# A change to a kernel

A Trainium2 kernel in Tile for eight cores. Each change is traced through the code before it is run; then its result is given, and at the end why.

## The reference

~~~python
import numpy as np
import jax
import jax.numpy as jnp
def _softmax(x, axis=-1):
    return jax.nn.softmax(x, axis=axis)
def _gelu(x):
    return jax.nn.gelu(x, approximate=True)
def _silu(x):
    return jax.nn.silu(x)
def _sigmoid(x):
    return jax.nn.sigmoid(x)
def _layernorm(x, axis=-1, eps=1e-05):
    m = jnp.mean(x, axis=axis, keepdims=True)
    v = jnp.var(x, axis=axis, keepdims=True)
    return (x - m) / jnp.sqrt(v + eps)
def _scatter_add(tgt, idx, src, axis=0):
    return tgt.at[idx].add(src)
def _segment_sum(src, seg, n):
    return jax.ops.segment_sum(src, seg, n)
kernel_name = 'mk_flamingo_gated_d1_seqx_r8_808dc8'
def setup_float32(seed: int=0):
    np.random.seed(seed)
    _w = jnp.asarray
    def _rec_inputs():
        import jax
        import jax.numpy as jnp
        _rk = jax.random.key(0)
        x = 7.22e-05 + 1 * jax.random.normal(jax.random.fold_in(_rk, 1), (2, 512, 128), jnp.float32)
        _lenS = 512 - jax.random.randint(jax.random.fold_in(_rk, 7), (2,), 0, max(1, 512 // 4) + 1, jnp.int32)
        _lenS2 = 32 - jax.random.randint(jax.random.fold_in(_rk, 8), (2,), 0, max(1, 32 // 4) + 1, jnp.int32)
        _ctx_1024P = jax.random.normal(jax.random.fold_in(_rk, 11), (2, 16, 128), jnp.float32)
        _ctx_1024c = jax.random.dirichlet(jax.random.fold_in(_rk, 511), 0.3 * jnp.ones((16,), jnp.float32), (2, 32))
        _ctx_1024t = jnp.einsum('bsk,bkd->bsd', _ctx_1024c, _ctx_1024P)
        _ctx_1024t = _ctx_1024t * jax.lax.rsqrt(jnp.mean(jnp.square(_ctx_1024t)) + 1e-12) * 0.953939
        ctx_1024 = 4.13588e-05 + 0.999923 * (_ctx_1024t + 0.3 * jax.random.normal(jax.random.fold_in(_rk, 611), (2, 32, 128), jnp.float32))
        _g = jax.random.normal(jax.random.fold_in(_rk, 9001), (2, 1), jnp.float32)
        _g = jnp.sign(_g) * jnp.maximum(jnp.abs(_g), 1.0) + (_g == 0) * 1.0
        g_xattn = _g[0]
        g_ffn = _g[1]
        return (x, ctx_1024, g_xattn, g_ffn)
    x, ctx_1024, g_xattn, g_ffn = _rec_inputs()
    def _L0_xattn_setup():
        import jax, jax.numpy as jnp
        import numpy as np
        EMBED = 128
        HEADS = 16
        HEAD_DIM = EMBED // HEADS
        key = jax.random.key(0)
        ks = jax.random.split(key, 10)
        B, N, M = (4, 256, 256)
        s = 1.0 / np.sqrt(EMBED)
        return {'xq': jax.random.normal(ks[0], (B, N, EMBED), jnp.float32), 'xk': jax.random.normal(ks[1], (B, M, EMBED), jnp.float32), 'xv': jax.random.normal(ks[2], (B, M, EMBED), jnp.float32), 'Wq': jax.random.normal(ks[3], (EMBED, EMBED), jnp.float32) * s, 'bq': jnp.zeros((EMBED,), jnp.float32), 'Wk': jax.random.normal(ks[4], (EMBED, EMBED), jnp.float32) * s, 'bk': jnp.zeros((EMBED,), jnp.float32), 'Wv': jax.random.normal(ks[5], (EMBED, EMBED), jnp.float32) * s, 'bv': jnp.zeros((EMBED,), jnp.float32), 'Wo': jax.random.normal(ks[6], (EMBED, EMBED), jnp.float32) * s}
    _L0_xattn_all = _L0_xattn_setup()
    _L0_xattn_in = {k: v for k, v in _L0_xattn_all.items() if k in ('Wq', 'bq', 'Wk', 'bk', 'Wv', 'bv', 'Wo')}
    del _L0_xattn_all
    def _L0_ffn_setup():
        import jax, jax.numpy as jnp
        import numpy as np
        HIDDEN = 128
        INTER = 512
        N_EXPERTS = 8
        TOP_K = 2
        INIT_STD = 0.02
        key = jax.random.key(0)
        ks = jax.random.split(key, 6)
        x = jax.random.normal(ks[0], (2, 128, HIDDEN), dtype=jnp.float32)
        Wg = jax.random.normal(ks[1], (N_EXPERTS, HIDDEN), dtype=jnp.float32) * INIT_STD
        W1 = jax.random.normal(ks[2], (N_EXPERTS, HIDDEN, INTER), dtype=jnp.float32) * INIT_STD
        b1 = jnp.zeros((N_EXPERTS, INTER), dtype=jnp.float32)
        W2 = jax.random.normal(ks[3], (N_EXPERTS, INTER, HIDDEN), dtype=jnp.float32) * INIT_STD
        b2 = jnp.zeros((N_EXPERTS, HIDDEN), dtype=jnp.float32)
        return {'x': x, 'Wg': Wg, 'W1': W1, 'b1': b1, 'W2': W2, 'b2': b2}
    _L0_ffn_all = _L0_ffn_setup()
    _L0_ffn_in = {k: v for k, v in _L0_ffn_all.items() if k in ('Wg', 'W1', 'b1', 'W2', 'b2')}
    del _L0_ffn_all
    return {'x': x, 'ctx_1024': ctx_1024, 'g_xattn': g_xattn, 'g_ffn': g_ffn, 'L0_xattn_Wq': _L0_xattn_in['Wq'], 'L0_xattn_bq': _L0_xattn_in['bq'], 'L0_xattn_Wk': _L0_xattn_in['Wk'], 'L0_xattn_bk': _L0_xattn_in['bk'], 'L0_xattn_Wv': _L0_xattn_in['Wv'], 'L0_xattn_bv': _L0_xattn_in['bv'], 'L0_xattn_Wo': _L0_xattn_in['Wo'], 'L0_ffn_Wg': _L0_ffn_in['Wg'], 'L0_ffn_W1': _L0_ffn_in['W1'], 'L0_ffn_b1': _L0_ffn_in['b1'], 'L0_ffn_W2': _L0_ffn_in['W2'], 'L0_ffn_b2': _L0_ffn_in['b2']}
def reference_float32(x, ctx_1024, g_xattn, g_ffn, L0_xattn_Wq, L0_xattn_bq, L0_xattn_Wk, L0_xattn_bk, L0_xattn_Wv, L0_xattn_bv, L0_xattn_Wo, L0_ffn_Wg, L0_ffn_W1, L0_ffn_b1, L0_ffn_W2, L0_ffn_b2):
    import jax
    import jax.numpy as jnp
    def _L0_xattn_ref(xq, xk, xv, Wq, bq, Wk, bk, Wv, bv, Wo):
        import jax, jax.numpy as jnp
        import numpy as np
        EMBED = 128
        HEADS = 16
        HEAD_DIM = EMBED // HEADS
        B, N, _ = xq.shape
        M = xk.shape[1]
        scale = HEAD_DIM ** (-0.5)
        q = (xq @ Wq.T + bq).reshape(B, N, HEADS, HEAD_DIM).transpose(0, 2, 1, 3)
        k = (xk @ Wk.T + bk).reshape(B, M, HEADS, HEAD_DIM).transpose(0, 2, 1, 3)
        v = (xv @ Wv.T + bv).reshape(B, M, HEADS, HEAD_DIM).transpose(0, 2, 1, 3)
        scores = jnp.einsum('bhnd,bhmd->bhnm', q, k) * scale
        weights = jax.nn.softmax(scores, axis=-1)
        out = jnp.einsum('bhnm,bhmd->bhnd', weights, v)
        out = out.transpose(0, 2, 1, 3).reshape(B, N, EMBED)
        return out @ Wo.T
    def _L0_ffn_ref(x, Wg, W1, b1, W2, b2):
        import jax, jax.numpy as jnp
        import numpy as np
        HIDDEN = 128
        INTER = 512
        N_EXPERTS = 8
        TOP_K = 2
        INIT_STD = 0.02
        orig_shape = x.shape
        xt = x.reshape(-1, HIDDEN)
        T = xt.shape[0]
        logits = xt @ Wg.T
        topk_logits, topk_idx = jax.lax.top_k(logits, TOP_K)
        w = jax.nn.softmax(topk_logits, axis=-1)
        rows = jnp.arange(T)[:, None]
        gates = jnp.zeros((T, N_EXPERTS), xt.dtype).at[rows, topk_idx].add(w)
        h = jnp.einsum('th,ehi->tei', xt, W1) + b1
        h = jax.nn.gelu(h, approximate=False)
        o = jnp.einsum('tei,eih->teh', h, W2) + b2
        y = jnp.einsum('te,teh->th', gates, o)
        return y.reshape(orig_shape)
    x = x + jnp.tanh(g_xattn[0]) * _L0_xattn_ref(_layernorm(x, axis=-1), ctx_1024, ctx_1024, L0_xattn_Wq, L0_xattn_bq, L0_xattn_Wk, L0_xattn_bk, L0_xattn_Wv, L0_xattn_bv, L0_xattn_Wo)
    x = x + jnp.tanh(g_ffn[0]) * _L0_ffn_ref(_layernorm(x, axis=-1), L0_ffn_Wg, L0_ffn_W1, L0_ffn_b1, L0_ffn_W2, L0_ffn_b2)
    return x
_drawn_inputs = setup_float32
def setup_float32(seed=0):
    import zlib
    import numpy as np
    out = dict(_drawn_inputs(seed))
    spreads = {'L0_xattn_bq': (0.0, 0.347),
     'L0_xattn_bk': (0.0, 0.8),
     'L0_xattn_bv': (0.0, 0.1),
     'L0_ffn_b1': (0.0, 0.562),
     'L0_ffn_b2': (0.0, 0.1)}
    factors = {}
    for name, (base, spread) in spreads.items():
        noise = np.random.default_rng([zlib.crc32(name.encode()), seed]).standard_normal(out[name].shape)
        drawn = base * np.exp(spread * noise) if base else spread * noise
        out[name] = jnp.asarray(drawn.astype(out[name].dtype))
    for name, factor in factors.items():
        out[name] = (out[name] * factor).astype(out[name].dtype)
    return out
def setup_inputs():
    return {k: jnp.asarray(v).astype(jnp.bfloat16) for k, v in setup_float32(0).items()}
def reference(**inputs):
    out = reference_float32(**{k: v.astype(jnp.float32) for k, v in inputs.items()})
    return jax.tree.map(lambda v: v.astype(jnp.bfloat16), out)
~~~

## The kernel

This version passes the check below.

~~~python
import numpy as np
import ml_dtypes
from concourse import mybir
import concourse.bass as bass
BF = mybir.dt.bfloat16
F32 = mybir.dt.float32
U32 = mybir.dt.uint32
ACT = mybir.ActivationFunctionType
ALU = mybir.AluOpType
AX = mybir.AxisListType
ENG = mybir.EngineType
def input_shard_spec():
    return {
        "x": (("core_a",), ("core_b", "hbm"), None),
        "ctx_1024": (("core_a",), None, None),
    }
def kernel(tc, ins, outs):
    with tc.sbuf_pool(name="sb", bufs=1) as sb, tc.psum_pool(name="ps", bufs=1) as ps:
        body(tc, ins, outs, sb, ps)
def body(tc, ins, outs, sb, ps):
    nc = tc.nc
    out = outs[0]
    x, ctx = ins["x"], ins["ctx_1024"]
    Wq, Wk, Wv, Wo = (ins["L0_xattn_" + n] for n in ("Wq", "Wk", "Wv", "Wo"))
    bq, bk, bv = (ins["L0_xattn_" + n] for n in ("bq", "bk", "bv"))
    Wg, W1, b1, W2, b2 = (ins["L0_ffn_" + n] for n in ("Wg", "W1", "b1", "W2", "b2"))
    V, A, P, T, SY = nc.vector, nc.scalar, nc.gpsimd, nc.tensor, nc.sync
    every = sb.tile([128, 1024], BF, name="every")
    with tc.manual_schedule(engines={ENG.PE, ENG.Activation, ENG.DVE, ENG.Pool, ENG.SP}):
        def S(shape, dt, name):
            return sb.tile(shape, dt, name=name)
        def bank(n, dt, name):
            return ps.tile([128, 512 if dt == F32 else 1024], dt, name=name, offset=2048 * n)
        def mm(o, l, r, start, stop):
            return T.matmul(o, l, r, start=start, stop=stop, skip_group_check=True)
        x_sb = S([128, 128], BF, "x_sb")
        ctx_sb = S([128, 128], BF, "ctx_sb")
        wk_sb, wq_sb, wv_sb, wo_sb = (S([128, 128], BF, n) for n in ("wk_sb", "wq_sb", "wv_sb", "wo_sb"))
        bkc, bvc = (S([128, 1], BF, n) for n in ("bkc", "bvc"))
        bqB = S([128, 128], BF, "bqB")
        gc = S([128, 2], BF, "gc")
        BR = S([128, 512], BF, "BR")
        wg_sb = S([128, 128], BF, "wg_sb")
        b2_sb = S([128, 128], BF, "b2_sb")
        w1_sb = S([128, 8, 512], BF, "w1_sb")
        w2_sb = S([128, 8, 4, 128], BF, "w2_sb")
        dummy = S([128, 512], BF, "dummy")
        ident = S([128, 128], BF, "ident")
        mask16 = S([128, 16], BF, "mask16")
        em = S([128, 4, 16], BF, "em")
        ones = S([128, 128], BF, "ones")
        eps = S([128, 1], F32, "eps")
        A.preload_act_table_set("natural_log_exp_and_others")
        V.memset(dummy[:], 0.0)
        V.memset(ident[:], 0.0)
        V.memset(mask16[:], 1.0)
        V.memset(em[:], 1.0)
        V.memset(eps[:], 1e-5)
        V.memset(ctx_sb[32:64, :], 0.0)
        V.memset(ctx_sb[64:128, :], 0.0)
        V.memset(BR[:], 0.0)
        V.memset(wg_sb[:], 0.0)
        V.memset(b2_sb[:], 0.0)
        V.memset(ones[:], 1.0)
        SY.dma_start(out=x_sb[:], in_=x[0])
        SY.dma_start(out=wk_sb[:], in_=Wk[:, :])
        SY.dma_start(out=wq_sb[:], in_=Wq[:, :])
        SY.dma_start(out=ctx_sb[0:32, :], in_=ctx[0])
        SY.dma_start(out=bkc[:], in_=bk[:].unsqueeze(1))
        SY.dma_start(out=bqB[:], in_=bq[:].unsqueeze(0).to_broadcast([128, 128]))
        SY.dma_start(out=wv_sb[:], in_=Wv[:, :])
        SY.dma_start(out=BR[0:8, :], in_=b1[:, :])
        SY.dma_start(out=gc[:, 0:1], in_=ins["g_xattn"][:].unsqueeze(0).to_broadcast([128, 1]))
        SY.dma_start(out=wo_sb[:], in_=Wo[:, :])
        SY.dma_start(out=bvc[:], in_=bv[:].unsqueeze(1))
        SY.dma_start(out=wg_sb[0:8, :], in_=Wg[:, :])
        SY.dma_start(out=gc[:, 1:2], in_=ins["g_ffn"][:].unsqueeze(0).to_broadcast([128, 1]))
        for e in range(0, 8, 2):
            SY.dma_start(out=w1_sb[:, e:e + 2, :], in_=W1[e:e + 2].rearrange("e h i -> h e i"))
        SY.dma_start(out=b2_sb[0:8, :], in_=b2[:, :])
        for e in range(0, 8, 2):
            SY.dma_start(out=w2_sb[:, e:e + 2], in_=W2[e:e + 2].rearrange("e (p c) h -> p e c h", c=4))
        P.affine_select(out=ident[:], in_=ident[:], compare_op=ALU.not_equal, fill=1.0, base=0,
                        pattern=[[-1, 128]], channel_multiplier=1)
        P.affine_select(out=mask16[:], in_=mask16[:], compare_op=ALU.is_ge, fill=0.0, base=0,
                        pattern=[[-8, 16]], channel_multiplier=1)
        P.affine_select(out=mask16[:], in_=mask16[:], compare_op=ALU.is_ge, fill=0.0, base=7,
                        pattern=[[8, 16]], channel_multiplier=-1)
        kmask = S([128, 16, 32], BF, "kmask")
        P.tensor_copy(kmask[:], mask16[:].unsqueeze(2).to_broadcast([128, 16, 32]))
        P.affine_select(out=em[:], in_=em[:], compare_op=ALU.is_ge, fill=0.0, base=0,
                        pattern=[[128, 4], [-32, 16]], channel_multiplier=1)
        P.affine_select(out=em[:], in_=em[:], compare_op=ALU.is_ge, fill=0.0, base=31,
                        pattern=[[-128, 4], [32, 16]], channel_multiplier=-1)
        ef = S([128, 4, 16, 8], BF, "ef")
        for j in range(4):
            P.tensor_copy(ef[:, j], em[:, j].unsqueeze(2).to_broadcast([128, 16, 8]))
        cent = S([128, 128], BF, "cent")
        P.tensor_scalar(cent[:], ident[:], -1.0 / 128, None, op0=ALU.add)
        iota = S([128, 8], F32, "iota")
        P.iota(iota[:], pattern=[[1, 8]], base=0, channel_multiplier=0, allow_small_or_imprecise_dtypes=True)
        wb = bank(5, F32, "wb")
        def warm(k, n=512):
            for _ in range(k):
                mm(wb[:, 0:n], dummy[:, 0:128], dummy[:, 0:n], True, True)
        def sel(r, n):
            return ident[:, r:r + 1].to_broadcast([128, n])
        b1v = BR[:].rearrange("e (p c) -> e p c", c=4)
        hp = {}
        hbank = (5, 6, 7, 2, 3, 0, 1, 4)
        def prefill(e):
            hp[e] = bank(hbank[e], F32, "hp%d" % e)
            for c in range(4):
                mm(hp[e][:, 128 * c:128 * c + 128], b1v[:, :, c], sel(e, 128), c == 0, False)
        warm(4)
        warm(2, 128)
        st1 = S([128, 6], F32, "st1")
        V.bn_stats(st1[:], x_sb[:])
        mv1 = S([128, 2], F32, "mv1")
        V.bn_aggr(mv1[:], st1[:])
        ln1, r1, s1 = (S([128, 1], F32, n) for n in ("ln1", "r1", "s1"))
        A.activation(ln1[:], mv1[:, 1:2], ACT.Ln, bias=eps[:])
        A.activation(r1[:], ln1[:], ACT.Exp, scale=-0.5)
        A.activation(s1[:], ln1[:], ACT.Exp, scale=0.5)
        xc = S([128, 128], BF, "xc")
        V.tensor_scalar(xc[:], x_sb[:], mv1[:, 0:1], None, op0=ALU.subtract)
        t0 = bank(0, BF, "t0")
        T.transpose(t0[:, 0:128], wk_sb[:], ident[:])
        wkT = S([128, 128], BF, "wkT")
        A.copy(wkT[:], t0[:, 0:128])
        warm(2, 128)
        t2 = bank(2, BF, "t2")
        T.transpose(t2[:, 0:128], wq_sb[:], ident[:])
        t3 = bank(1, BF, "t3")
        T.transpose(t3[:, 0:128], xc[:], ident[:])
        wqT = S([128, 128], BF, "wqT")
        A.copy(wqT[:], t2[:, 0:128])
        t1 = bank(3, BF, "t1")
        T.transpose(t1[:, 0:128], ctx_sb[:], ident[:])
        dg1 = S([128, 128], BF, "dg1")
        V.tensor_scalar(dg1[:], ident[:], r1[:], None, op0=ALU.mult)
        xcT = S([128, 128], BF, "xcT")
        V.tensor_copy(xcT[:], t3[:, 0:128])
        ctxT = S([128, 4, 32], BF, "ctxT")
        V.tensor_copy(ctxT[:], t1[:, 0:32].unsqueeze(1).to_broadcast([128, 4, 32]))
        dgs = S([128, 128], BF, "dgs")
        V.tensor_scalar(dgs[:], ident[:], s1[:], None, op0=ALU.mult)
        rb = bank(4, F32, "rb")
        mm(rb[:, 0:128], ones[:], dg1[:], True, True)
        q0 = bank(0, F32, "q0")
        mm(q0[:, 0:128], wqT[:], xcT[:], True, False)
        kt = bank(1, F32, "kt")
        mm(kt[:, 0:32], wkT[:], ctxT[:, 0], True, True)
        ktb = S([128, 32], BF, "ktb")
        A.activation(ktb[:], kt[:, 0:32], ACT.Identity, bias=bkc[:])
        mm(q0[:, 0:128], bqB[:], dgs[:], False, True)
        rbs = S([128, 128], F32, "rbs")
        V.tensor_copy(rbs[:], rb[:, 0:128])
        qT = S([128, 128], BF, "qT")
        V.tensor_tensor(qT[:], q0[:, 0:128], rbs[:], op=ALU.mult)
        KB = S([128, 16, 32], BF, "KB")
        for i in range(2):
            V.tensor_tensor(KB[:, 8 * i:8 * i + 8], ktb[:].unsqueeze(1).to_broadcast([128, 8, 32]),
                            kmask[:, 8 * i:8 * i + 8], op=ALU.mult)
        KBf = KB[:].rearrange("p h m -> p (h m)")
        xtp = bank(7, BF, "xtp")
        T.transpose(xtp[:, 0:128], x_sb[:], ident[:])
        t5 = bank(5, BF, "t5")
        T.transpose(t5[:, 0:128], wv_sb[:], ident[:])
        wvT = S([128, 128], BF, "wvT")
        A.copy(wvT[:], t5[:, 0:128])
        sA, sB = bank(2, F32, "sA"), bank(3, F32, "sB")
        sTA, sTB = bank(1, F32, "sTA"), bank(4, F32, "sTB")
        nm = S([128, 16], BF, "nm")
        nmx = S([128, 16, 32], BF, "nmx")
        nmxf = nmx[:].rearrange("p h m -> p (h m)")
        pT = S([128, 512], BF, "pT")
        for i, s in enumerate((sA, sB)):
            mm(s[:, 0:256], qT[:], KBf[:, 256 * i:256 * i + 256], True, True)
            V.tensor_reduce(nm[:, 8 * i:8 * i + 8], s[:, 0:256].rearrange("p (h m) -> p h m", h=8), AX.X, ALU.max,
                            negate=True)
            A.copy(nmx[:, 8 * i:8 * i + 8], nm[:, 8 * i:8 * i + 8].unsqueeze(2).to_broadcast([128, 8, 32]))
        for i, s in enumerate((sTA, sTB)):
            for j in range(2):
                k = 256 * i + 128 * j
                mm(s[:, 128 * j:128 * j + 128], KBf[:, k:k + 128], qT[:], j == 0, False)
        v4 = bank(6, F32, "v4")
        mm(v4[:, 0:128], ctxT[:].rearrange("p j m -> p (j m)"), wvT[:], True, True)
        wop = bank(5, F32, "wop")
        mm(wop[:, 0:128], wo_sb[:], cent[:], True, True)
        mm(wop[:, 128:256], wo_sb[:], ident[:], False, True)
        for i, s in enumerate((sTA, sTB)):
            for j in range(2):
                k = 256 * i + 128 * j
                mm(s[:, 128 * j:128 * j + 128], nmxf[:, k:k + 128], ident[:], False, j == 1)
            A.activation(pT[:, 256 * i:256 * i + 256], s[:, 0:256], ACT.Exp, scale=8 ** -0.5)
        tg = S([128, 2], F32, "tg")
        A.activation(tg[:], gc[:], ACT.Exp, scale=2.0)
        v4b = S([128, 128], BF, "v4b")
        V.tensor_copy(v4b[:], v4[:, 0:128])
        VB = S([128, 4, 128], BF, "VB")
        V.tensor_tensor(VB[:], v4b[:].unsqueeze(1).to_broadcast([128, 4, 128]),
                        ef[:].rearrange("p j h d -> p j (h d)"), op=ALU.mult)
        xT = S([128, 128], BF, "xT")
        V.tensor_copy(xT[:], xtp[:, 0:128])
        V.tensor_scalar(tg[:], tg[:], 1e30, 1.0, op0=ALU.min, op1=ALU.add)
        V.reciprocal(tg[:], tg[:])
        V.tensor_scalar(tg[:], tg[:], -2.0, 1.0, op0=ALU.mult, op1=ALU.add)
        woT = S([128, 256], BF, "woT")
        V.tensor_scalar(woT[:], wop[:, 0:256], tg[:, 0:1], None, op0=ALU.mult)
        hg = S([128, 2], F32, "hg")
        V.tensor_scalar(hg[:, 0:1], tg[:, 1:2], 0.5, None, op0=ALU.mult)
        V.tensor_scalar(hg[:, 1:2], tg[:, 1:2], -0.5, None, op0=ALU.mult)
        prefill(1)
        smp, otp = bank(2, F32, "smp"), bank(3, F32, "otp")
        for j in range(4):
            mm(smp[:, 0:128], ef[:, j].rearrange("p h d -> p (h d)"), pT[:, 128 * j:128 * j + 128], j == 0, j == 3)
        for j in range(4):
            mm(otp[:, 0:128], VB[:, j], pT[:, 128 * j:128 * j + 128], j == 0, j == 3)
        lsm = S([128, 128], F32, "lsm")
        A.activation(lsm[:], smp[:, 0:128], ACT.Ln)
        rsm = S([128, 128], F32, "rsm")
        A.activation(rsm[:], lsm[:], ACT.Exp, scale=-1.0)
        bvb = bvc[:].to_broadcast([128, 128])
        x2c, x2r = bank(0, F32, "x2c"), bank(1, F32, "x2r")
        mm(x2c[:, 0:128], xT[:], cent[:], True, False)
        mm(x2r[:, 0:128], xT[:], ident[:], True, False)
        mm(x2c[:, 0:128], bvb, woT[:, 0:128], False, False)
        mm(x2r[:, 0:128], bvb, woT[:, 128:256], False, False)
        T.transpose(xtp[:, 128:256], wg_sb[:], ident[:])
        wgT = S([128, 8], BF, "wgT")
        V.tensor_copy(wgT[:], xtp[:, 128:136])
        prefill(0)
        oT = S([128, 128], BF, "oT")
        V.tensor_tensor(oT[:], otp[:, 0:128], rsm[:], op=ALU.mult)
        mm(x2c[:, 0:128], oT[:], woT[:, 0:128], False, True)
        mm(x2r[:, 0:128], oT[:], woT[:, 128:256], False, True)
        sq = S([128, 128], F32, "sq")
        ss = S([128, 1], F32, "ss")
        A.activation(sq[:], x2c[:, 0:128], ACT.Square, accum_out=ss[:])
        x2s = S([128, 128], F32, "x2s")
        V.tensor_copy(x2s[:], x2r[:, 0:128])
        ln2 = S([128, 1], F32, "ln2")
        r2 = S([128, 1], F32, "r2")
        A.activation(ln2[:], ss[:], ACT.Ln, scale=1.0 / 128, bias=eps[:])
        A.activation(r2[:], ln2[:], ACT.Exp, scale=-0.5)
        A.preload_act_table_set("gelu_and_others")
        prefill(2)
        prefill(3)
        prefill(4)
        prefill(6)
        xm = S([128, 128], BF, "xm")
        V.tensor_scalar(xm[:], x2c[:, 0:128], r2[:], None, op0=ALU.mult)
        xmp = bank(4, BF, "xmp")
        T.transpose(xmp[:, 0:128], xm[:], ident[:])
        xmT = S([128, 128], BF, "xmT")
        V.tensor_copy(xmT[:], xmp[:, 0:128])
        prefill(5)
        hT = {}
        def up(e):
            w1v = w1_sb[:, e, :].rearrange("k (p c) -> k p c", c=4)
            for c in range(4):
                mm(hp[e][:, 128 * c:128 * c + 128], w1v[:, :, c], xmT[:], False, c == 3)
            hT[e] = S([128, 512], BF, "hT%d" % e)
            A.activation(hT[e][:], hp[e][:], ACT.Gelu)
        acc = {0: x2s, 1: None}
        mine = S([128, 128], BF, "mine")
        def down(e):
            o = bank(hbank[e if e < 7 else 0], F32, "o%d" % e)[:, 0:128]
            mm(o, sel(e, 128), b2_sb[:], True, False)
            for c in range(4):
                mm(o, hT[e][:, 128 * c:128 * c + 128], w2_sb[:, e, c], False, c == 3)
            if e == 1:
                na = S([128, 128], F32, "acc1")
                V.tensor_scalar(na[:], o, G[:, 1:2], None, op0=ALU.mult)
                acc[1] = na
                return
            if e == 6:
                na = S([128, 128], F32, "acc_s")
                V.tensor_tensor(na[:], acc[0][:], acc[1][:], op=ALU.add)
                acc[0] = acc[1] = na
            na = mine if e == 7 else S([128, 128], F32, "acc%d" % e)
            V.scalar_tensor_tensor(na[:], o, G[:, e:e + 1], acc[e % 2][:], op0=ALU.mult, op1=ALU.add)
            acc[e % 2] = na
            if e == 6:
                acc[1] = na
        up(0)
        lgp = bank(4, F32, "lgp")
        mm(lgp[:, 0:8], xmT[:], wgT[:], True, True)
        lg = S([128, 8], F32, "lg")
        V.tensor_copy(lg[:], lgp[:, 0:8])
        top = S([128, 8], F32, "top")
        V.max(top[:], lg[:])
        dl = S([128, 1], F32, "dl")
        V.tensor_tensor(dl[:], top[:, 0:1], top[:, 1:2], op=ALU.subtract)
        up(1)
        th = S([128, 1], F32, "th")
        A.activation(th[:], dl[:], ACT.Tanh, scale=0.5)
        idx = S([128, 8], U32, "idx")
        V.max_index(idx[:], top[:], lg[:])
        idf = S([128, 2], F32, "idf")
        V.tensor_copy(idf[:], idx[:, 0:2])
        wab = S([128, 2], F32, "wab")
        V.tensor_scalar(wab[:, 0:1], th[:], hg[:, 0:1], hg[:, 0:1], op0=ALU.mult, op1=ALU.add)
        V.tensor_scalar(wab[:, 1:2], th[:], hg[:, 1:2], hg[:, 0:1], op0=ALU.mult, op1=ALU.add)
        g1 = S([128, 8], F32, "g1")
        V.tensor_scalar(g1[:], iota[:], idf[:, 0:1], wab[:, 0:1], op0=ALU.is_equal, op1=ALU.mult)
        g2 = S([128, 8], F32, "g2")
        V.tensor_scalar(g2[:], iota[:], idf[:, 1:2], wab[:, 1:2], op0=ALU.is_equal, op1=ALU.mult)
        G = S([128, 8], F32, "G")
        V.tensor_tensor(G[:], g1[:], g2[:], op=ALU.add)
        up(2)
        up(3)
        up(4)
        prefill(7)
        up(5)
        down(0)
        up(6)
        down(1)
        up(7)
        for e in range(2, 8):
            down(e)
    with tc.collective(replica_groups=[list(range(8))], shared_outs=[every[:]], sems=1) as cc:
        (recv,) = cc.sems
        n = cc.remote_dma_broadcast_einops(every[:], mine[:], remote_sem=recv,
                                           repeat="R (a b) f -> S (R a) (b f)", sizes={"b": 8})
        cc.wait_inc(recv, n, acquire=[every[:]])
    of = out[:, :, :].flatten().rearrange("(p f) -> p f", p=128)
    nc.sync.dma_start(out=of, in_=every[:])
~~~

## The check

Each version is built for the chip and then run in the instruction-level simulator with its race detector on. The run must end, and the outputs must be finite and agree with the reference within bounds. A version can fail by a data race, a semaphore race, a deadlock, NaN or inf, wrong values, a read of memory that it has not written, or a refusal by the build. The simulator fills memory that was never written with NaN and refuses most reads of bytes that still belong to an earlier tile. Tile gives a tile its slot at its first write; tiles of one tag take their slots in the order in which the code first writes them, while other ready work may be reordered; a deadlock over slots is found when the kernel is built.

## Change 1, to the kernel above

~~~diff
--- before.py
+++ after.py
@@ -2,6 +2,7 @@
 import ml_dtypes
 from concourse import mybir
 import concourse.bass as bass
+from concourse.libnrt import PhysicalAddress, get_dma_mask_from_physical, logical_to_physical_core_id
 BF = mybir.dt.bfloat16
 F32 = mybir.dt.float32
 U32 = mybir.dt.uint32
@@ -25,7 +26,7 @@
     bq, bk, bv = (ins["L0_xattn_" + n] for n in ("bq", "bk", "bv"))
     Wg, W1, b1, W2, b2 = (ins["L0_ffn_" + n] for n in ("Wg", "W1", "b1", "W2", "b2"))
     V, A, P, T, SY = nc.vector, nc.scalar, nc.gpsimd, nc.tensor, nc.sync
-    every = sb.tile([128, 1024], BF, name="every")
+    gat = nc.dram_tensor("gat", [1024, 128], BF)
     with tc.manual_schedule(engines={ENG.PE, ENG.Activation, ENG.DVE, ENG.Pool, ENG.SP}):
         def S(shape, dt, name):
             return sb.tile(shape, dt, name=name)
@@ -320,10 +321,19 @@
         up(7)
         for e in range(2, 8):
             down(e)
-    with tc.collective(replica_groups=[list(range(8))], shared_outs=[every[:]], sems=1) as cc:
+    lg2ph = [[logical_to_physical_core_id(k, node, trn_type="TRN2") for k in range(128)] for node in range(4)]
+    with tc.collective(replica_groups=[list(range(8))], shared_outs=[gat[:, :]], sems=1) as cc:
         (recv,) = cc.sems
-        n = cc.remote_dma_broadcast_einops(every[:], mine[:], remote_sem=recv,
-                                           repeat="R (a b) f -> S (R a) (b f)", sizes={"b": 8})
-        cc.wait_inc(recv, n, acquire=[every[:]])
+        for arm in tc.SwitchCoreId([ENG.Pool]):
+            rank = arm.logical % 8
+            dst = lg2ph[arm.node_id_4][arm.logical - rank]
+            pa = PhysicalAddress.from_phys(dst)
+            mask = get_dma_mask_from_physical(arm.pa.phys, dst)
+            cc.remote_dma(gat[rank * 128:rank * 128 + 128, :], mine[:], remote_sem=recv, pid=pa.pnc,
+                          routing_id=pa.rid, dma_engine_mask=mask)
+            if rank == 0:
+                n = sum(bin(get_dma_mask_from_physical(lg2ph[arm.node_id_4][arm.logical + r], dst)).count("1")
+                        for r in range(8))
+                cc.wait_inc(recv, n, acquire=[gat[:, :]])
     of = out[:, :, :].flatten().rearrange("(p f) -> p f", p=128)
-    nc.sync.dma_start(out=of, in_=every[:])
+    nc.sync.dma_start(out=of, in_=gat[:, :].flatten().rearrange("(p f) -> p f", p=128))
~~~

### Trace

1. The diff, hunk by hunk.
 - Import: `PhysicalAddress`, `get_dma_mask_from_physical`, `logical_to_physical_core_id`.
 - `every`, an SBUF tile [128, 1024] in bf16, goes. `gat`, a DRAM tensor [1024, 128] in bf16, replaces it.
 - A table `lg2ph` of 4 nodes × 128 logical cores is built in Python.
 - In the collective, `shared_outs` becomes `gat[:, :]`. The broadcast becomes one `cc.remote_dma` per arm of `tc.SwitchCoreId([ENG.Pool])`. `cc.wait_inc` moves under `if rank == 0`.
 - The last DMA on SP reads `gat` instead of `every`.

2. Space and the rest of the body. `every` took 1024 × 2 = 2048 bytes per partition; its removal frees SBUF. No PSUM bank, tag or compute line changes. `mine` is still written by `down(7)` through `V.scalar_tensor_tensor(na[:], ...)` with `na = mine`, before the collective in program order. The source is therefore written under the same name.

3. Is the new layout the same as the old? Before, "R (a b) f -> S (R a) (b f)" with b = 8 put row 8a + b of rank R at partition 16R + a, columns 128b + f. Its flat position is (16R + a)·1024 + 128b + f = (128R + 8a + b)·128 + f. Now rank R writes `gat[rank * 128:rank * 128 + 128, :]`, so row 8a + b lies at (128R + 8a + b)·128 + f. These are equal. Rank 0 covers rows 0–127, rank 3 rows 384–511, rank 7 rows 896–1023; together all 1024 rows, without overlap. `gat[:, :].flatten().rearrange("(p f) -> p f", p=128)` gives [128, 1024], which matches `of`, since 2·512·128 = 131072 = 128·1024.

4. Are the operands legal? `mine` is SBUF and `gat` is DRAM; DMA reaches both, and PSUM is not involved. Source and destination are [128, 128] bf16, so there is no cast. Each destination row is one 256-byte run. No element of `gat` is named twice by one DMA. Nothing printed shows a transposing DMA that could meet these remote writes: the transposes here are on TensorE.

5. Where does each send go? For logical core 0, rank = 0 and `dst = lg2ph[node][0]`. For logical core 3, rank = 3 and `dst = lg2ph[node][3 - 3]`, the same core. For logical core 7, `dst` is again entry 0. With a group at 8..15, logical 11 gives rank 3 and entry 8. So every arm of a group addresses one physical core: that of rank 0. `pid=pa.pnc` and `routing_id=pa.rid` come from `PhysicalAddress.from_phys(dst)` and are alike in all eight arms. No arm names any other core.

6. Does the wait count fit? Rank 0 adds the number of set bits of `get_dma_mask_from_physical(lg2ph[...][arm.logical + r], dst)` for r = 0..7. A sender uses `get_dma_mask_from_physical(arm.pa.phys, dst)`. If `arm.pa.phys` equals the table entry for that logical core, the masks are the same ones. The Trainium skill's DMA page says that engines finish separately and that only the full count means all data landed; a sum over all eight senders asks for the full count, provided `remote_dma` posts one increment per engine in the mask. The body of `remote_dma` is not printed, so this rests on the printed pairing, and shows no mismatch.

7. Which waits went with the removed block? Before, every core ran `cc.wait_inc(recv, n, acquire=[every[:]])`. Now only the arm with rank 0 has it. Could a core with rank 1..7 hang? It has no wait on `recv` left, so no. Could rank 0 hang? All eight arms send before the arm's wait, rank 0 to itself included. Nothing in the printed lines forms a cycle.

8. On rank 0, is the output DMA ordered after the receive? The wait carries `acquire=[gat[:, :]]`, and the SP read of `gat` follows it in the program. The dependency is drawn from the acquired range, as it was for `every`, though now it comes out of a switch arm. The read then has all 1024 rows written.

9. What does the output DMA read on rank 1? `nc.sync.dma_start(out=of, in_=gat[:, :]...)` stands outside both the switch and `if rank == 0`, so it runs on all eight cores. Who writes rank 1's `gat`? The only writer in the kernel is `cc.remote_dma(gat[...])`, and by step 5 its destination is always rank 0's core. There is no local memset or DMA into `gat`. Rank 1 writes its rows 128–255 into rank 0's copy and none into its own.

10. Could rank 1's `gat` be the same bytes as rank 0's? The skill's overview puts two cores on one HBM stack, so eight cores span four stacks; at least six cores could not share rank 0's allocation. The code passes `pid` and `routing_id` to select a core, which treats `gat` as one tensor per core. Ranks 1 to 7 thus read 131072 elements each that no instruction wrote, and store them in `out`. Under the simulator those bytes are NaN.

11. Does it matter whether only rank 0's `out` is compared? The printed lines do not say how the eight outputs are collected. The passing version filled `out` on every core. If only core 0's result counted, and an unwritten DRAM read went unremarked in a DMA, the version would get through, because steps 3, 6 and 8 leave rank 0 correct. That is the main doubt.

12. Weighing. On rank 0 the gather looks complete: layout, count and acquire agree. On ranks 1–7 the unconditional final DMA reads a `gat` that nothing wrote, on every schedule. The forecast is a failure by reading memory never written; the same fault could also be reported as NaN in those cores' outputs. The unprinted collection rule leaves a real chance of a pass.

Verdict before the run: it reads memory that it has not written, or goes out of bounds (chance of passing: 34 in 100).

### Result

The version produced NaN or inf.

~~~text
concourse.bass_interp.WorkerFailure: Worker process crashed during simulation: 2 (exit code 1), 5 (exit code 1), 7 (exit code 1)
Worker 2 raised bass_rust.NonfiniteError: gat has 131072 nan elements, 100%
(The other workers' errors are in this exception's `raised`, and on stderr.)
~~~

## Why change 1 failed

Another version passed the same check. Against the failing version:

~~~diff
--- before.py
+++ after.py
@@ -321,10 +321,11 @@
         up(7)
         for e in range(2, 8):
             down(e)
+    of = out[:, :, :].flatten().rearrange("(p f) -> p f", p=128)
     lg2ph = [[logical_to_physical_core_id(k, node, trn_type="TRN2") for k in range(128)] for node in range(4)]
     with tc.collective(replica_groups=[list(range(8))], shared_outs=[gat[:, :]], sems=1) as cc:
         (recv,) = cc.sems
-        for arm in tc.SwitchCoreId([ENG.Pool]):
+        for arm in tc.SwitchCoreId([ENG.Pool, ENG.SP]):
             rank = arm.logical % 8
             dst = lg2ph[arm.node_id_4][arm.logical - rank]
             pa = PhysicalAddress.from_phys(dst)
@@ -335,5 +336,4 @@
                 n = sum(bin(get_dma_mask_from_physical(lg2ph[arm.node_id_4][arm.logical + r], dst)).count("1")
                         for r in range(8))
                 cc.wait_inc(recv, n, acquire=[gat[:, :]])
-    of = out[:, :, :].flatten().rearrange("(p f) -> p f", p=128)
-    nc.sync.dma_start(out=of, in_=gat[:, :].flatten().rearrange("(p f) -> p f", p=128))
+                nc.sync.dma_start(out=of, in_=gat[:, :].flatten().rearrange("(p f) -> p f", p=128))
~~~

The last line, `nc.sync.dma_start(out=of, in_=gat[:, :].flatten()...)`, stands after the switch and runs on all eight cores. The only writer of `gat` is `cc.remote_dma`, whose target is always rank 0: `dst = lg2ph[arm.node_id_4][arm.logical - rank]`. Rank 0's copy gets all 1024 rows; each other core's own copy gets none, so its DMA reads 1024 × 128 = 131072 NaN elements. That is the message's "131072 nan elements, 100%", raised on worker 2; workers 5 and 7 crashed too.

`wait_inc` cannot supply the data. It only declares a count, and a reader after the join waits for the largest count over the arms, which the join pads for the others. Ranks 1 to 7 therefore get past it with an empty buffer. The deciding rule comes from the code: a core may read of `gat` only what some send addressed to it.

The repair adds `ENG.SP` to the switch and moves the output DMA under `if rank == 0`. Only the core that received then reads. This cures the fault: the passing version writes `out` on rank 0 alone, so the other cores' copies were not needed.

On a chip, not run, rank 0's result would be whole and the others would store leftover bytes that nobody needs, so only the checker objects.

The trace in hindsight. The failure and its cause were forecast; the kind ranked first was the unwritten read, and the message reports it as NaN, which step 12 named as the alternative. Steps 5 and 9 decided it: every send goes to rank 0, and the final DMA runs everywhere.

Step 7 is false where it says a core with rank 1..7 "has no wait on `recv` left": its output DMA follows the join and waits for the largest count, to which the join pads its arm. Its conclusion of no hang holds.

Step 11's doubt rested on an unprinted collection rule. The message settles that a DMA reading unwritten DRAM in a float dtype such as bf16 is caught; the passing version shows that rank 0's `out` is enough. Step 6 leaned on the unprinted `remote_dma`; the passing version keeps that count.

To carry over. When a broadcast to all cores becomes a gather to one rank, check that every later read of the gathered buffer runs only on that rank; a wait count padded at the join brings no data to the others.
